# A change to a kernel

A Trainium2 kernel in raw Bass. Each change is traced through the code before it is run; then its result is given, and at the end why.

## The inputs

The reference program's inputs, by name, type and shape:

~~~text
x: float32 [128, 128, 128]
adj: float32 [128, 128]
L0_gnn_Wg0: float32 [128, 128]
L0_gnn_bg0: float32 [128]
L0_gnn_Wg1: float32 [128, 128]
L0_gnn_bg1: float32 [128]
L0_gnn_Wih: float32 [4, 512, 128]
L0_gnn_Whh: float32 [4, 512, 128]
L0_gnn_bih: float32 [4, 512]
L0_gnn_bhh: float32 [4, 512]
L1_gnn_W: float32 [128, 384]
L2_gnn_W1: float32 [256, 128]
L2_gnn_b1: float32 [256]
L2_gnn_g1: float32 [256]
L2_gnn_be1: float32 [256]
L2_gnn_W2: float32 [128, 256]
L2_gnn_b2: float32 [128]
L2_gnn_g2: float32 [128]
L2_gnn_be2: float32 [128]
L3_gnn_W: float32 [3, 128, 128]
L3_gnn_bias: float32 [128]
~~~

## The kernel

This version passes the check below. Parts that the changes do not touch are left out, as marked.

~~~python
from contextlib import ExitStack
import concourse.bass as bass
from concourse import mybir
ALU = mybir.AluOpType
ACT = mybir.ActivationFunctionType
AX = mybir.AxisListType
F32 = mybir.dt.float32
F32R = mybir.dt.float32r
BF16 = mybir.dt.bfloat16
P = 128
EPS = 1e-5
MASKED = -1e30
LANES = 3
LB = 8
LC = LB * P
HALF = LC // 2
GB = 4
# ... lines 18 to 24 stand in the diff
load_0 load_1 load_2 load_3 load_4 load_5 load_6 load_7 load_8 load_9 load_10 load_11 load_12 load_13 load_14
load_15
"""
PE_ORDER = """
gcn0_0 gcn0_1 gcn1_0 gcn1_1 gcn2_0 gcn2_1 gcn3_0 gcn3_1 lstm0_0 lstm1_0 lstm0_1 lstm1_1 gcn0_2 lstm2_0 gcn1_2
# ... lines 30 to 161 left out
def wait_if(eng, sem, value):
    if not (isinstance(value, int) and value <= 0):
        eng.wait_ge(sem, value)
def gnn_stack(nc, x_sbd, adj, adjT, Wg0, bg0, Wg1, bg1, WihT, WhhT, bih, bhh, Wqkv, W1T, b1, g1, be1,
              W2T, b2, g2, be2, W3, bias3, out_tbd):
    B = x_sbd.shape[1]
    UNITS = B // LB
    GROUPS = B // GB
    STEPS = lstm_steps()
# ... lines 171 to 179 left out
        for at, (what, n, unit) in enumerate(order):
            do(at, what, n, unit, unit % LANES, unit // LANES)
    def groups(eng, order, do, pairs=2):
        for head in range(2 * pairs):
            for what, part, late in order:
                if head >= late:
                    do(what, part, head - late, (head - late) % 2)
        with eng.Fori(pairs, GROUPS // 2) as i:
            for head in range(2):
                for what, part, late in order:
                    do(what, part, i * 2 + (head - late), (head - late) % 2)
        for head in range(GROUPS, GROUPS + max(late for _, _, late in order)):
            for what, part, late in order:
                if late > head - GROUPS:
                    do(what, part, head - late, (head - late) % 2)
# ... lines 195 to 208 left out
    with ctx:
        def sb(name, cols, dt=F32):
            return ctx.enter_context(nc.sbuf_tensor(name, [P, cols], dt))
        def sem(name):
            return ctx.enter_context(nc.semaphore(name))
        def lane_sems(name):
            return [sem(f"{name}_{s}") for s in range(LANES)]
        banks = ctx.enter_context(nc.psum_tensor("banks", [P, 8, 512], F32))
        xs_all = sb("x_all", B * P)
        consts = sb("consts", 1024)
        mask = sb("mask", GC, BF16)
        ident_bf = sb("ident_bf", P, BF16)
        class Area:
            def __init__(self, whole, at=0):
                self.whole, self.at = whole, at
            def take(self, cols):
                self.at += cols
                assert self.at <= self.whole.shape[1], (self.at, self.whole.shape)
                return self.whole[:, self.at - cols:self.at]
        def pair(pool, cols):
            return (pool.take(cols), pool.take(cols))
        def cut(hl, a, b):
            return (hl[0][:, a:b], hl[1][:, a:b])
        c = Area(consts)
        ident = c.take(P)
        out_bias = c.take(1)
        lstm_bias = c.take(SKIPS * 4)
        bias_parts = c.take(2 * SKIPS * 4)
        minus_half = c.take(2 * LB)
# ... lines 238 to 244 stand in the diff
        ones_sq = c.take(P)
        wqkv_r = pair(Area(sb("wqkv_rounded", 2 * 3 * P, F32R)), 3 * P)
        early = ExitStack()
        r = Area(early.enter_context(nc.sbuf_tensor("early_rounded", [P, LANES * 4 * LC + 2 * (7 * 4 + 3) * P + 4 * P],
                                                    F32R)))
        order = list(range(1, LANES)) + [0]
        mid_h = {lane: (pair(r, LC), pair(r, LC)) for lane in order}
# ... lines 252 to 273 left out
        w1_r = pair(kept_r, 2 * P)
        hatT_r = pair(kept_r, P)
        assert kept_r.whole.shape[1] + 14 * P <= (LANES - 1) * 4 * LC
        kept = Area(sb("kept_scratch", 14 * P + GROUPS * 18))
        raw2 = {"w1": kept.take(2 * P), "w2": kept.take(2 * P), "w3": kept.take(3 * P), "hatT": kept.take(P),
                "adjk": kept.take(3 * P)}
        nadj, nadjT, diag = kept.take(P), kept.take(P), kept.take(P)
        splits2 = [("w1", w1_r), ("hatT", hatT_r)]
        bn1_stats = kept.take(GROUPS * 2 * 6)
        bn2_stats = kept.take(GROUPS * 6)
# ... lines 284 to 298 stand in the diff
        mix_f = [f3.take(GB * 3 * P) for _ in range(2)]
        z_f, oT_f = f3.take(GC), f3.take(GC)
        y3 = [f3.take(GC) for _ in range(2)]
        y4 = [f3.take(GC) for _ in range(2)]
        x3_f = [f3.take(GC) for _ in range(4)]
        o_f = [f3.take(GC) for _ in range(2)]
        x2_back = [f3.take(GC) for _ in range(2)]
# ... lines 306 to 308 left out
        weights_in, lstm_weights_in, lstm_weights_lo = sem("weights_in"), sem("lstm_weights_in"), sem("lstm_weights_lo")
        late_weights_in = sem("late_weights_in")
        ident_zero, ident_one = sem("ident_zero"), sem("ident_one")
        weights_hi, weights_lo = sem("weights_hi"), sem("weights_lo")
        rowsum_product = sem("rowsum_product")
        rows_zero, rows_hi, rows_made, consts_made = sem("rows_zero"), sem("rows_hi"), sem("rows_made"), sem("consts_made")
        pow_ready = sem("pow_ready")
        ones_made = sem("ones_made")
# ... lines 317 to 331 left out
        def mm3(pe, out, wt, mv, start=True, stop=True):
            pe.matmul(out, wt[0], mv[0], start=start, stop=False)
            pe.matmul(out, wt[1], mv[0], start=False, stop=False)
            return pe.matmul(out, wt[0], mv[1], start=False, stop=stop)
        def each_batch(ap):
            return ap.unsqueeze(1).broadcast_to([P, LB // 2, P])
        def f32(ap):
            return ap.bitcast(F32)
        def by_batch(ap, n):
            return ap.rearrange("q (b t) -> q b t", b=n)
# ... lines 342 to 347 left out
        def turned(ap):
            return ap.rearrange("q (b t) -> q t b", b=LB // 2)
        def windows(ap, step):
            p, t, half, nw, _ = step
# ... lines 352 to 369 left out
        def ln_cols(s, nb):
            t = small[s]
            st = t[:, 0:6 * nb].rearrange("q (b k) -> q b k", k=6)
            rest = [t[:, 6 * LB + j * LB:6 * LB + j * LB + nb] for j in range(6)]
            return st, rest
        def ln_statistics(dve, y, s, nb, work, base, done, negate=False):
# ... lines 376 to 378 left out
            ins.then_inc(work, 1)
            dve.wait_ge(work, base + 1)
            nc.vector.tensor_tensor(d, st[:, :, 1], st[:, :, 4], ALU.subtract)
            nc.vector.scalar_tensor_tensor(out=m2, in0=st[:, :, 2], scalar=P * EPS, in1=st[:, :, 5],
                                           op0=ALU.add, op1=ALU.add).then_inc(work, 1)
            dve.wait_ge(work, base + 2)
            nc.vector.scalar_tensor_tensor(out=q, in0=d, scalar=0.25, in1=d, op0=ALU.mult, op1=ALU.mult)
            nc.vector.scalar_tensor_tensor(out=mean, in0=d, scalar=-0.5 if negate else 0.5, in1=st[:, :, 4],
                                           op0=ALU.mult, op1=ALU.subtract if negate else ALU.add).then_inc(work, 1)
            dve.wait_ge(work, base + 3)
            nc.vector.scalar_tensor_tensor(out=var, in0=m2, scalar=1.0 / P, in1=q,
                                           op0=ALU.mult, op1=ALU.add).then_inc(done, 1)
        def ln_moments(pool, s, nb, work, base, done):
            st, (d, m2, q, mean, var, half) = ln_cols(s, nb)
            pool.wait_ge(work, base + 1)
            nc.gpsimd.tensor_tensor(d, st[:, :, 1], st[:, :, 4], ALU.subtract)
            nc.gpsimd.tensor_tensor(m2, st[:, :, 2], st[:, :, 5], ALU.add).then_inc(work, 1)
            pool.wait_ge(work, base + 2)
            nc.gpsimd.tensor_tensor(half, d, minus_half[:, 0:nb], ALU.mult)
# ... lines 398 to 404 stand in the diff
            st, _ = ln_cols(s, nb)
            for b in range(nb):
                ins = nc.vector.bn_stats(st[:, b, :], y[:, b * P:(b + 1) * P])
            return ins
        def ln_rstd(s, nb):
            _, (_, _, _, _, var, rstd) = ln_cols(s, nb)
            return nc.gpsimd.tensor_tensor(rstd, var, minus_half[:, 0:nb], ALU.pow)
        def ln_apply(dst, y, s, nb):
            _, (_, _, _, mean, _, rstd) = ln_cols(s, nb)
            for b in range(nb):
                ins = nc.vector.tensor_scalar(dst[:, b * P:(b + 1) * P], y[:, b * P:(b + 1) * P],
                                              mean[:, b:b + 1], rstd[:, b:b + 1], ALU.subtract, ALU.mult)
            return ins
        def late_cols(u):
            t = late_small[:, u * 24 * GB:(u + 1) * 24 * GB]
# ... lines 420 to 435 stand in the diff
        late_hi, late_lo = sem("late_hi"), sem("late_lo")
        x2_hi, x2_lo, agg_sums, agg_kept, agg_hi, agg_lo = (sem("x2_hi"), sem("x2_lo"), sem("agg_sums"),
                                                            sem("agg_kept"), sem("agg_hi"), sem("agg_lo"))
        w1_sums, bn1_done = sem("w1_sums"), sem("bn1_done")
        bn_work_done, bn_var, bn_rstd = sem("bn_work_done"), sem("bn_var"), sem("bn_rstd")
        aggb_hi, aggb_lo, w1b_sums, hid_kept = sem("aggb_hi"), sem("aggb_lo"), sem("w1b_sums"), sem("hid_kept")
        w2_sums, z_kept, bn2_done = sem("w2_sums"), sem("z_kept"), sem("bn2_done")
        z_scaled, z_turned, y3_made, y4_made = sem("z_scaled"), sem("z_turned"), sem("y3_made"), sem("y4_made")
        late_work, late_var, late_rstd, shift4 = sem("late_work"), sem("late_var"), sem("late_rstd"), sem("shift4")
        x3_kept, mixed, mixes_kept = sem("x3_kept"), sem("mixed"), sem("mixes_kept")
        w3_sums, w3_kept, o_turned = sem("w3_sums"), sem("w3_kept"), sem("o_turned")
# ... lines 447 to 454 stand in the diff
            return xs_all[:, bass.ds(g * n, n)]
        def batches_of(unit):
            return slice(unit * LB, (unit + 1) * LB)
        block = ctx.enter_context(nc.Block())
        @block.sync
        def _(sp):
            def load(dst, src, sem=weights_in):
                sp.dma_start(dst, src).then_inc(sem, 16)
# ... lines 463 to 468 left out
            def do(at_event, what, n, unit, lane, rr):
# ... lines 470 to 476 left out
            for dst, src in ((raw2["w1"], W1T), (raw2["w2"], W2T), (raw2["w3"], W3), (nadj, adj), (nadjT, adjT)):
                sp.dma_start(dst, src).then_inc(late_weights_in, 16)
            sp.dma_start(out_bias, bias3.unsqueeze(1)).then_inc(late_weights_in, 16)
# ... lines 480 to 483 left out
            def rows(g):
# ... lines 485 to 512 left out
        def _(pool):
# ... lines 514 to 521 left out
            for n, (name, (hi, lo)) in enumerate(splits[:3]):
                pool.wait_ge(weights_hi, n + 1)
                nc.gpsimd.tensor_tensor(lo, raw[name], f32(hi), ALU.subtract).then_inc(weights_lo, 1)
            pool.wait_ge(pow_ready, 1)
            ORDER = order_of(POOL_ORDER)
            def do(at_event, what, n, unit, lane, rr):
# ... lines 528 to 531 left out
                if what == "cast":
                    src, dst, view = state_parts(n, lane)
                    pool.wait_ge(states[lane], rr * NSTEP + n + 1)
                    nc.gpsimd.tensor_copy(view(dst[0]), view(src)).then_inc(states_hi[lane], 1)
# ... lines 536 to 540 left out
            for k, (comp, sign) in enumerate(((ALU.is_equal, 1), (ALU.is_gt, 1), (ALU.is_gt, -1))):
                nc.gpsimd.affine_select(out=raw2["adjk"][:, k * P:(k + 1) * P], in_=nadjT, compare_op=comp, fill=0.0,
# ... lines 543 to 545 left out
            def do(what, part, g, place):
                if what == "copy":
                    wait_if(pool, x_turned, g)
                    nc.gpsimd.tensor_copy(xg, xcols(g)).then_inc(xg_copied, 1)
                    if isinstance(g, int) and g == 0:
                        prepare()
# ... lines 552 to 571 stand in the diff
            def split_late_weights():
# ... lines 573 to 579 stand in the diff
            pool.wait_ge(bn_var, 2)
            nc.gpsimd.tensor_tensor(bn_work[:, 8:9], bn_work[:, 6:7], minus_half[:, 0:1], ALU.pow)\
              .then_inc(bn_rstd, 1)
            def do(what, part, g, place):
                pool.wait_ge(late_var, g + 1)
                wait_if(pool, out_ready, g - 5)
                wait_if(pool, x3_kept, min(g - 1, GROUPS) if isinstance(g, int) else g - 1)
                _, _, _, mean, var, rstd = late_cols(place % 2)
                lo = GB if isinstance(g, int) and g >= GROUPS else 0
                hi = GB if isinstance(g, int) and g < 4 else 2 * GB
# ... lines 590 to 592 left out
                if hi == GB:
                    nc.gpsimd.memset(shift_cols[:, (place % 2) * GB:(place % 2) * GB + GB], 0.0).then_inc(shift4, 1)
                else:
                    nc.gpsimd.tensor_tensor(shift_cols[:, (place % 2) * GB:(place % 2) * GB + GB],
                                            mean[:, GB:2 * GB], rstd[:, GB:2 * GB], ALU.mult).then_inc(shift4, 1)
# ... lines 598 to 605 left out
        def _(act):
            def copy(dst, src):
                return nc.scalar.activation(dst, src, ACT.Copy)
# ... lines 609 to 625 left out
            def do(at_event, what, n, unit, lane, rr):
# ... lines 627 to 629 left out
                if what == "gcn":
                    for half in range(2):
                        cols = slice(half * HALF, (half + 1) * HALF)
# ... lines 633 to 642 left out
                if what == "gates":
                    step = STEPS[n]
                    cols = step_cols(step)
                    if n:
                        act.wait_ge(states[lane], rr * NSTEP + n)
                    for j, gate in enumerate(step[4]):
                        act.wait_ge(gate_sums[lane], rr * NGATE + gate_at[n] + j + 1)
                        at = (step[0] - 1) * 4 + gate
                        nc.scalar.activation(gate_f[lane][gate][:, 0:cols],
                                             bank(bank_set("lstm", n, unit), gate)[:, 0:cols],
                                             ACT.Tanh if gate == G else ACT.Sigmoid,
                                             bias=lstm_bias[:, at:at + 1]).then_inc(gates_open[lane], 1)
                if what == "tanh":
                    cols = step_cols(STEPS[n])
# ... lines 657 to 660 left out
            def do(what, part, g, place):
                if what == "turned":
                    act.wait_ge(x_turned, g + 1)
                    wait_if(act, v_sums, g)
                    copy(xT_r[0], banks[:, 4, :]).then_inc(xT_hi, 1)
                    if isinstance(g, int) and g == 1:
                        act.wait_ge(adjk_made, 3)
                        act.wait_ge(hat_turned, 1)
                        for name, (hi, _) in splits2:
# ... lines 670 to 706 stand in the diff
                for m in range(2):
                    act.wait_ge(w1b_sums, g * 2 + m + 1)
                    wait_if(act, w2_sums, g - 1)
                    nc.scalar.activation(hid_f[u][m], banks[:, 2 * u + m, :], ACT.Relu, bias=bn_work[:, 14 + m:15 + m],
                                         scale=bn_work[:, 10 + m:11 + m]).then_inc(hid_kept, 1)
            def second_sums(i, u):
                g = i * 2 + u
                act.wait_ge(w2_sums, g + 1)
                copy(xcols(g), banks[:, 4 + u, :]).then_inc(z_kept, 1)
# ... lines 716 to 728 left out
            def do(what, part, g, place):
                if what == "scaled":
                    wait_if(act, z_turned, g)
                    nc.scalar.activation(z_f, xcols(g), ACT.Identity, bias=bn_work[:, 14:15],
                                         scale=bn_work[:, 10:11]).then_inc(z_scaled, 1)
# ... lines 734 to 742 left out
                if what == "norm":
                    act.wait_ge(shift4, g + 5)
                    wait_if(act, out_stored[place % 2], (g - place % 2) * 8)
                    _, _, _, _, _, rstd = late_cols(place % 2)
                    for b in range(GB):
                        at = (place % 2) * GB + b
                        ins = nc.scalar.activation(o_f[place % 2][:, b * P:(b + 1) * P],
                                                   y4[place % 2][:, b * P:(b + 1) * P], ACT.Identity,
                                                   bias=shift_cols[:, at:at + 1], scale=rstd[:, GB + b:GB + b + 1])
                    ins.then_inc(out_ready, 1)
            late_groups(act, [("norm", 0, 6), ("sums", 0, 4), ("scaled", 0, 0), ("mixed", 0, 3), ("mixed", 1, 3), ("mixed", 2, 3),
                              ("mixed", 3, 3)], do)
        @block.vector
        def _(dve):
# ... lines 757 to 776 left out
            def do(at_event, what, n, unit, lane, rr):
                if what == "gcn":
                    for half in range(2):
                        cols = slice(half * HALF, (half + 1) * HALF)
# ... lines 781 to 795 left out
                if what == "cell":
                    step = STEPS[n]
                    p, t, _, _, gates = step
                    cols = step_cols(step)
# ... lines 800 to 812 left out
                if what == "hidden":
# ... lines 814 to 820 left out
                    nc.vector.tensor_tensor(view(src), like_windows(gate_f[lane][O], step),
                                            like_windows(gate_f[lane][G], step), ALU.mult).then_inc(states[lane], 1)
                if what == "low":
                    src, dst, view = state_parts(n, lane)
# ... lines 825 to 827 left out
                if what == "residual":
                    for half in range(2):
                        cols = slice(half * HALF, (half + 1) * HALF)
                        dve.wait_ge(h_turned[lane], rr * 2 + half + 1)
                        nc.vector.tensor_tensor(h_f[lane][:, cols], x_in[lane][:, cols],
                                                bank(bank_set(what, n, unit), half), ALU.add)\
# ... lines 834 to 836 left out
                    ln_statistics(dve, h_f[lane], lane, LB, norm_work[lane], rr * 5 + 2, variances[lane])
                if what == "norm":
                    dve.wait_ge(rstds[lane], rr + 1)
                    ln_apply(xcols(unit, LC), h_f[lane], lane, LB).then_inc(x1_kept[lane], 1)
# ... lines 841 to 848 stand in the diff
            nc.vector.tensor_tensor(nadjT, nadjT, ident, ALU.add).then_inc(hat_work_done, 1)
            dve.wait_ge(hat_work_done, 1)
            nc.vector.tensor_reduce(out=hat_work[:, 0:1], in_=nadj, axis=AX.X, op=ALU.add)
            nc.vector.tensor_reduce(out=hat_work[:, 1:2], in_=nadjT, axis=AX.X, op=ALU.add)
            nc.vector.tensor_tensor(diag, nadj, ident, ALU.mult).then_inc(hat_work_done, 1)
            dve.wait_ge(hat_work_done, 2)
            nc.vector.tensor_reduce(out=hat_work[:, 2:3], in_=diag, axis=AX.X, op=ALU.add)
            nc.vector.tensor_tensor(hat_work[:, 3:4], hat_work[:, 0:1], hat_work[:, 1:2], ALU.add)\
              .then_inc(hat_work_done, 1)
            dve.wait_ge(hat_work_done, 3)
            nc.vector.tensor_tensor(hat_work[:, 4:5], hat_work[:, 3:4], hat_work[:, 2:3], ALU.subtract)\
              .then_inc(hat_work_done, 1)
            def do(what, part, g, place):
# ... lines 862 to 936 stand in the diff
                ins = nc.vector.bn_aggr(bn_work[:, 2 * m:2 * m + 2], bn1_v[:, m, :, :].rearrange("q g k -> q (g k)"))
            ins.then_inc(bn_work_done, 1)
            dve.wait_ge(bn_work_done, 1)
            mv = bn_work[:, 0:4].rearrange("q (m k) -> q m k", k=2)
            nc.vector.tensor_tensor(bn_work[:, 4:6], mv[:, :, 0], bn_cols[:, 0:2], ALU.add).then_inc(bn_work_done, 1)
            nc.vector.tensor_scalar(bn_work[:, 6:8], mv[:, :, 1], EPS, None, ALU.add).then_inc(bn_var, 1)
            dve.wait_ge(bn_work_done, 2)
            nc.vector.tensor_tensor(bn_work[:, 12:14], bn_cols[:, 0:2], bn_work[:, 4:6], ALU.subtract)\
# ... lines 945 to 954 left out
            def agg_parts(i, u):
                g = i * 2 + u
                wait_if(dve, w1b_sums, (g - 2) * 2 + 2)
                nc.vector.tensor_copy(agg_r[u][0], xcols(g)).then_inc(aggb_hi, 1)
                dve.wait_ge(aggb_hi, g + 1)
                nc.vector.tensor_tensor(agg_r[u][1], xcols(g), f32(agg_r[u][0]), ALU.subtract).then_inc(aggb_lo, 1)
            def second_stats(i, u):
# ... lines 962 to 964 left out
                dst = bn2_stats[:, at:at + 6] if isinstance(at, int) else bn2_stats[:, bass.ds(at, 6)]
# ... lines 966 to 996 left out
            def statistics(k, third, fourth, place):
                st, d, m2, mean, var, _ = late_cols(place % 2)
                lo, hi = (0 if third else GB), (2 * GB if fourth else GB)
                d, m2, mean, var = (col[:, lo:hi] for col in (d, m2, mean, var))
                st = st[:, lo:hi, :]
# ... lines 1002 to 1016 left out
            def add_third(g, place):
                st = late_cols(place % 2)[0]
# ... lines 1019 to 1028 left out
            def add_fourth(g, place):
                st = late_cols(place % 2)[0]
# ... lines 1031 to 1037 left out
            def norm_third(g, place):
                _, _, _, mean, _, rstd = late_cols(place % 2)
# ... lines 1040 to 1066 left out
        def _(pe):
# ... lines 1068 to 1086 left out
            def do(at_event, what, n, unit, lane, rr):
# ... lines 1088 to 1136 left out
                if what == "residual":
                    banks_free(at_event)
                    pe.wait_ge(states[lane], rr * NSTEP + NSTEP)
                    for half in range(2):
                        for b in range(LB // 2):
                            state = batch_major(h_f[lane], half)[:, b, :]
                            ins = pe.transpose(bank(banks_of, half)[:, b * P:(b + 1) * P], state, ident)
                        ins.then_inc(h_turned[lane], 1)
# ... lines 1145 to 1245 stand in the diff
                pe.wait_ge(aggb_lo, g + 1)
                for m in range(2):
                    wait_if(pe, hid_kept, (g - 2) * 2 + m + 1)
                    mm3(pe, banks[:, 2 * u + m, :], cut(w1_r, m * P, (m + 1) * P), agg_r[u]).then_inc(w1b_sums, 1)
# ... lines 1250 to 1271 left out
            pe.wait_ge(bn2_done, GROUPS)
            pe.wait_ge(z_kept, GROUPS)
            def do(what, part, g, place):
# ... lines 1275 to 1337 left out
~~~

## The check

Each version is built for the chip and then run in the instruction-level simulator with its race detector on. The run must end, and the outputs must be finite and agree with the reference within bounds. A version can fail by a data race, a semaphore race, a deadlock, NaN or inf, wrong values, a read of memory that it has not written, or a refusal by the build. The simulator fills memory that was never written with NaN and refuses most reads of bytes that still belong to an earlier tile.

## Change 1, to the kernel above

~~~diff
--- before.py
+++ after.py
@@ -18,7 +18,6 @@
 GC = GB * P
 HEADS = 4
 DH = P // HEADS
-VW = 2 * DH
 SKIPS = 4
 I, F, G, O = range(4)
 SP_ORDER = """
@@ -238,7 +237,6 @@
         bn_cols = c.take(16)
         bn_work = c.take(32)
         small = [c.take(6 * LB + 6 * LB) for _ in range(LANES)]
-        rden = c.take(GB * HEADS)
         maxes = c.take(GB * HEADS)
         shift_cols = c.take(2 * GB)
         hat_work = c.take(8)
@@ -284,15 +282,16 @@
         x2_r = pair(kept_r, GC)
         agg_r = [pair(kept_r, GC) for _ in range(2)]
         mid = ExitStack()
-        rm = Area(mid.enter_context(nc.sbuf_tensor("attention_rounded", [P, 20 * GC], F32R)))
-        xT_r, q_r = pair(rm, GC), pair(rm, GC)
-        kd_r = [pair(rm, HEADS * GC) for _ in range(2)]
-        fm = Area(mid.enter_context(nc.sbuf_tensor("attention_scratch", [P, 18 * GC], F32)))
+        rm = Area(mid.enter_context(nc.sbuf_tensor("attention_rounded", [P, 2 * GC], F32R)))
+        xT_r = pair(rm, GC)
+        fm = Area(mid.enter_context(nc.sbuf_tensor("attention_scratch", [P, 17 * GC], F32)))
         xg = fm.take(GC)
-        prob = [fm.take(HEADS * P) for _ in range(GB)]
+        q_f, k_f = fm.take(GC), fm.take(GC)
+        prob = [fm.take(2 * HEADS * P) for _ in range(2)]
         probT = [fm.take(HEADS * P) for _ in range(GB)]
-        vals = [fm.take(GB * HEADS * VW) for _ in range(2)]
-        attT = [fm.take(GC) for _ in range(2)]
+        vals = [fm.take(GB * HEADS * DH) for _ in range(2)]
+        attT = fm.take(GC)
+        dens = [fm.take(2 * P) for _ in range(2)]
         y_f, x2_f = fm.take(GC), fm.take(GC)
         mid.close()
         f3 = Area(sb("late_scratch", 21 * GC))
@@ -398,7 +397,7 @@
             nc.gpsimd.tensor_scalar(m2, m2, 1.0 / P, EPS, ALU.mult, ALU.add).then_inc(work, 1)
             pool.wait_ge(work, base + 3)
             nc.gpsimd.tensor_tensor(q, half, half, ALU.mult)
-            nc.gpsimd.tensor_tensor(mean, st[:, :, 4], half, ALU.subtract).then_inc(work, 1)
+            nc.gpsimd.tensor_tensor(mean, half, st[:, :, 4], ALU.subtract).then_inc(work, 1)
             pool.wait_ge(work, base + 4)
             nc.gpsimd.tensor_tensor(var, m2, q, ALU.add).then_inc(done, 1)
         def ln_sums(y, s, nb):
@@ -420,16 +419,15 @@
             st = t[:, 0:12 * GB].rearrange("q (b k) -> q b k", k=6)
             return [st] + [t[:, (12 + 2 * j) * GB:(14 + 2 * j) * GB] for j in range(5)]
         xg_copied, x_turned, xT_hi, xT_lo = sem("xg_copied"), sem("x_turned"), sem("xT_hi"), sem("xT_lo")
-        k_sums, k_hi, k_lo, q_sums, q_hi, q_lo = (sem("k_sums"), sem("k_hi"), sem("k_lo"), sem("q_sums"),
-                                                  sem("q_hi"), sem("q_lo"))
-        v_sums, v_kept, v_ones, k_zeros, k0_zeros = (sem("v_sums"), sem("v_kept"), sem("v_ones"), sem("k_zeros"),
-                                                    sem("k0_zeros"))
+        k_sums, k_kept, q_sums, q_kept = sem("k_sums"), sem("k_kept"), sem("q_sums"), sem("q_kept")
+        v_sums, v_kept = sem("v_sums"), sem("v_kept")
         scores, row_max, shifted, exps = sem("scores"), sem("row_max"), sem("shifted"), sem("exps")
         prob_turned, probT_kept, attended = sem("prob_turned"), sem("probT_kept"), sem("attended")
         y_sums = sem("y_sums")
-        att_kept, att_turned = sem("att_kept"), sem("att_turned")
+        inverted, divided, att_turned = sem("inverted"), sem("divided"), sem("att_turned")
         att_work, var2, rstd2, x2_kept = sem("att_work"), sem("var2"), sem("rstd2"), sem("x2_kept")
-        ATT_WORK = 6
+        shift2 = sem("shift2")
+        ATT_WORK = 4
         hat_work_done, hat_pow, hat_product, hat_turned = (sem("hat_work_done"), sem("hat_pow"),
                                                            sem("hat_product"), sem("hat_turned"))
         adjk_made = sem("adjk_made")
@@ -447,8 +445,8 @@
         x2_stored, x2_loaded = sem("x2_stored"), [sem(f"x2_loaded_{u}") for u in range(2)]
         out_ready, out_stored = sem("out_ready"), [sem(f"out_stored_{u}") for u in range(2)]
         NCONV, NLSTM = 5, 6
-        def key_block(ap, h):
-            return ap.rearrange("q (b h j) -> q b h j", b=GB, h=HEADS)[h * DH:(h + 1) * DH, :, h, :]
+        def heads_of(ap):
+            return ap.rearrange("q (h b j) -> q h b j", h=HEADS, b=GB // 2)
         def xcols(g, n=GC):
             if isinstance(g, int):
                 return xs_all[:, g * n:(g + 1) * n]
@@ -552,20 +550,16 @@
                     if isinstance(g, int) and g == 1:
                         split_late_weights()
                 if what == "rstd":
-                    ln_moments(pool, 0, GB, att_work, g * ATT_WORK + 2, var2)
+                    ln_moments(pool, 0, GB, att_work, g * ATT_WORK, var2)
                     pool.wait_ge(var2, g + 1)
                     ln_rstd(0, GB).then_inc(rstd2, 1)
-                if what == "add":
-                    pool.wait_ge(att_work, g * ATT_WORK + 2)
-                    nc.gpsimd.tensor_tensor(y_f, y_f, xcols(g), ALU.add).then_inc(y_sums, 1)
+                    pool.wait_ge(rstd2, g + 1)
+                    _, (_, _, _, mean, _, rstd) = ln_cols(0, GB)
+                    nc.gpsimd.tensor_tensor(shift_cols[:, 0:GB], mean, rstd, ALU.mult).then_inc(shift2, 1)
                 if what == "x2_low":
                     pool.wait_ge(x2_hi, g + 1)
                     nc.gpsimd.tensor_tensor(x2_r[1], x2_f, f32(x2_r[0]), ALU.subtract).then_inc(x2_lo, 1)
             def prepare():
-                for part in kd_r[1]:
-                    nc.gpsimd.memset(f32(part), 0.0).then_inc(k_zeros, 1)
-                for v in vals:
-                    nc.gpsimd.memset(v, 1.0).then_inc(v_ones, 1)
                 pool.wait_ge(hat_work_done, 4)
                 nc.gpsimd.tensor_tensor(hat_work[:, 5:6], hat_work[:, 4:5], minus_half[:, 0:1], ALU.pow)\
                   .then_inc(hat_pow, 1)
@@ -573,7 +567,7 @@
                 for n, (name, (hi, lo)) in enumerate(splits2):
                     pool.wait_ge(late_hi, n + 1)
                     nc.gpsimd.tensor_tensor(lo, raw2[name], f32(hi), ALU.subtract).then_inc(late_lo, 1)
-            groups(pool, [("add", 0, 3), ("rstd", 0, 3), ("copy", 0, 0), ("x2_low", 0, 3)], do, pairs=3)
+            groups(pool, [("copy", 0, 0), ("rstd", 0, 3), ("x2_low", 0, 3)], do, pairs=3)
             pool.wait_ge(bn_var, 1)
             nc.gpsimd.tensor_tensor(bn_work[:, 8:10], bn_work[:, 6:8], minus_half[:, 0:2], ALU.pow)\
               .then_inc(bn_rstd, 1)
@@ -670,37 +664,44 @@
                             copy(hi, raw2[name]).then_inc(late_hi, 1)
                 if what == "keys":
                     act.wait_ge(k_sums, g + 1)
-                    if isinstance(g, int) and g < 2:
-                        act.wait_ge(k_zeros if g else k0_zeros, 2)
-                    wait_if(act, scores, (g - 1) * GB)
-                    for h in range(HEADS):
-                        copy(key_block(kd_r[place][0], h), by_batch(banks[h * DH:(h + 1) * DH, 4, :], GB))\
-                            .then_inc(k_hi, 1)
+                    wait_if(act, scores, g)
+                    copy(k_f, banks[:, 4, :]).then_inc(k_kept, 1)
                 if what == "queries":
                     act.wait_ge(q_sums, g + 1)
-                    wait_if(act, scores, g * GB)
-                    nc.scalar.activation(q_r[0], banks[:, 5, :], ACT.Copy, scale=DH ** -0.5).then_inc(q_hi, 1)
+                    wait_if(act, scores, g)
+                    nc.scalar.activation(q_f, banks[:, 5, :], ACT.Copy, scale=DH ** -0.5).then_inc(q_kept, 1)
+                if what == "values":
+                    act.wait_ge(v_sums, g + 1)
+                    wait_if(act, attended, (g - 1) * GB)
+                    copy(vals[place], banks[:, 6, :]).then_inc(v_kept, 1)
                 if what == "exp":
-                    act.wait_ge(shifted, g * GB + part + 1)
+                    act.wait_ge(shifted, g * 2 + part + 1)
                     nc.scalar.activation(prob[part], prob[part], ACT.Exp).then_inc(exps, 1)
                 if what == "probT":
                     act.wait_ge(prob_turned, g * GB + part + 1)
                     wait_if(act, attended, (g - 1) * GB + part + 1)
-                    copy(probT[part], banks[:, 2 + part % 2, :]).then_inc(probT_kept, 1)
-                if what == "attended":
-                    act.wait_ge(attended, g * GB + GB)
-                    for j in range(2):
-                        copy(attT[j], banks[:, 6 + j, :]).then_inc(att_kept, 1)
+                    copy(probT[part], banks[:, 6, :]).then_inc(probT_kept, 1)
+                if what == "norm":
+                    act.wait_ge(shift2, g + 1)
+                    wait_if(act, x2_lo, g)
+                    wait_if(act, x2_stored, g * 16)
+                    _, (_, _, _, _, _, rstd) = ln_cols(0, GB)
+                    for b in range(GB):
+                        ins = nc.scalar.activation(x2_f[:, b * P:(b + 1) * P], y_f[:, b * P:(b + 1) * P], ACT.Identity,
+                                                   bias=shift_cols[:, b:b + 1], scale=rstd[:, b:b + 1])
+                    ins.then_inc(x2_kept, 1)
                 if what == "round":
                     act.wait_ge(x2_kept, g + 1)
                     wait_if(act, agg_sums, g)
                     copy(x2_r[0], x2_f).then_inc(x2_hi, 1)
                 if what == "aggregated":
                     act.wait_ge(agg_sums, g + 1)
-                    wait_if(act, w1_sums, g * 2)
-                    copy(agg_r[0][0], banks[:, 4, :]).then_inc(agg_hi, 1)
+                    wait_if(act, w1_sums, (g - 1) * 2)
+                    copy(agg_r[place][0], banks[:, 4, :]).then_inc(agg_hi, 1)
                     copy(xcols(g), banks[:, 4, :]).then_inc(agg_kept, 1)
-            groups(act, [("turned", 0, 2), ("exp", 2, 3), ("probT", 0, 3), ("keys", 0, 2), ("probT", 1, 3), ("probT", 2, 3), ("exp", 3, 3), ("queries", 0, 2), ("probT", 3, 3), ("round", 0, 4), ("attended", 0, 3), ("exp", 0, 2), ("exp", 1, 2), ("aggregated", 0, 4)], do, pairs=3)
+            groups(act, [("keys", 0, 1), ("queries", 0, 1), ("exp", 0, 2), ("values", 0, 1), ("turned", 0, 0), ("probT", 0, 2),
+                         ("probT", 1, 2), ("exp", 1, 2), ("probT", 2, 2), ("aggregated", 0, 4), ("probT", 3, 2),
+                         ("norm", 0, 3), ("round", 0, 3)], do, pairs=3)
             act.wait_ge(bn_work_done, 6)
             def hidden(i, u):
                 g = i * 2 + u
@@ -841,8 +842,6 @@
             cycles(ORDER, do)
             for lane in range(LANES):
                 dve.wait_ge(x1_kept[lane], units_of(lane))
-            for part in kd_r[0]:
-                nc.vector.memset(f32(part), 0.0).then_inc(k0_zeros, 1)
             dve.wait_ge(late_weights_in, 16 * LATE)
             dve.wait_ge(adjk_made, 3)
             nc.vector.tensor_tensor(nadj, nadj, ident, ALU.add)
@@ -862,75 +861,47 @@
                 if what == "turned":
                     dve.wait_ge(xT_hi, g + 1)
                     nc.vector.tensor_tensor(xT_r[1], banks[:, 4, :], f32(xT_r[0]), ALU.subtract).then_inc(xT_lo, 1)
-                if what == "keys":
-                    dve.wait_ge(k_hi, g * HEADS + HEADS)
-                    for h in range(HEADS):
-                        hi, lo = (key_block(kd_r[place][j], h) for j in range(2))
-                        ins = nc.vector.tensor_tensor(lo, by_batch(banks[h * DH:(h + 1) * DH, 4, :], GB), f32(hi),
-                                                      ALU.subtract)
-                    ins.then_inc(k_lo, 1)
-                if what == "queries":
-                    dve.wait_ge(q_hi, g + 1)
-                    nc.vector.scalar_tensor_tensor(out=q_r[1], in0=banks[:, 5, :], scalar=DH ** -0.5, in1=f32(q_r[0]),
-                                                   op0=ALU.mult, op1=ALU.subtract).then_inc(q_lo, 1)
-                    if isinstance(g, int) and g == 0:
-                        finish_hat()
-                if what == "values":
-                    dve.wait_ge(v_sums, g + 1)
-                    if isinstance(g, int) and g == 0:
-                        dve.wait_ge(v_ones, 2)
-                    wait_if(dve, attended, (g - 1) * GB)
-                    nc.vector.tensor_copy(vals[place].rearrange("q (n d) -> q n d", d=VW)[:, :, 0:DH],
-                                          banks[:, 5, :].rearrange("q (n d) -> q n d", d=DH)).then_inc(v_kept, 1)
                 if what == "soft":
-                    dve.wait_ge(scores, g * GB + part + 1)
-                    score = banks[:, part % 2, :].rearrange("q (h j) -> q h j", h=HEADS)
-                    largest = maxes[:, part * HEADS:(part + 1) * HEADS]
+                    dve.wait_ge(scores, g + 1)
+                    score = banks[:, 0:HEADS, part * 2 * P:(part + 1) * 2 * P].rearrange("q h (b j) -> q h b j", b=GB // 2)
+                    n = GB // 2 * HEADS
+                    largest = maxes[:, part * n:(part + 1) * n].rearrange("q (h b) -> q h b", h=HEADS)
                     nc.vector.tensor_reduce(out=largest, in_=score, axis=AX.X, op=ALU.max).then_inc(row_max, 1)
-                    dve.wait_ge(row_max, g * GB + part + 1)
-                    wait_if(dve, prob_turned, (g - 1) * GB + part + 1)
-                    nc.vector.tensor_tensor(prob[part].rearrange("q (h j) -> q h j", h=HEADS), score,
-                                            largest.unsqueeze(2).broadcast_to([P, HEADS, P]),
+                    dve.wait_ge(row_max, g * 2 + part + 1)
+                    wait_if(dve, prob_turned, (g - 1) * GB + 2 * part + 2)
+                    nc.vector.tensor_tensor(heads_of(prob[part]), score,
+                                            largest.unsqueeze(3).broadcast_to([P, HEADS, GB // 2, P]),
                                             ALU.subtract).then_inc(shifted, 1)
                 if what == "divide":
+                    dve.wait_ge(attended, g * GB + 2 * part + 2)
+                    wait_if(dve, att_turned, g)
+                    nc.vector.reciprocal(dens[part], banks[:, 7, 2 * P:4 * P]).then_inc(inverted, 1)
+                    dve.wait_ge(inverted, g * 2 + part + 1)
+                    nc.vector.tensor_tensor(attT[:, part * 2 * P:(part + 1) * 2 * P], banks[:, 7, 0:2 * P],
+                                            dens[part], ALU.mult).then_inc(divided, 1)
+                if what == "add":
                     dve.wait_ge(att_turned, g + 1)
-                    n = GB * HEADS // 2
-                    outs = [banks[:, 6 + j, :].rearrange("q (b h d) -> q b h d", b=GB, h=2) for j in range(2)]
-                    dens = [rden[:, j * n:(j + 1) * n].rearrange("q (b h) -> q b h", h=2) for j in range(2)]
-                    for j in range(2):
-                        ins = nc.vector.reciprocal(dens[j].unsqueeze(3), outs[j][:, :, :, DH:DH + 1])
-                    ins.then_inc(att_work, 1)
-                    dve.wait_ge(att_work, g * ATT_WORK + 1)
-                    for j in range(2):
-                        dst = y_f.rearrange("q (b k h d) -> q b k h d", b=GB, k=2, h=2)[:, :, j, :, :]
-                        ins = nc.vector.tensor_tensor(dst, outs[j][:, :, :, 0:DH],
-                                                      dens[j].unsqueeze(3).broadcast_to([P, GB, 2, DH]), ALU.mult)
-                    ins.then_inc(att_work, 1)
-                if what == "add":
+                    wait_if(dve, x2_kept, g)
+                    nc.vector.tensor_tensor(y_f, banks[:, 7, :], xcols(g), ALU.add).then_inc(y_sums, 1)
                     dve.wait_ge(y_sums, g + 1)
                     ln_sums(y_f, 0, GB).then_inc(att_work, 1)
-                if what == "norm":
-                    dve.wait_ge(rstd2, g + 1)
-                    wait_if(dve, x2_lo, g)
-                    wait_if(dve, x2_stored, g * 16)
-                    ln_apply(x2_f, y_f, 0, GB).then_inc(x2_kept, 1)
                 if what == "agg_low":
                     dve.wait_ge(agg_kept, g + 1)
-                    nc.vector.tensor_tensor(agg_r[0][1], banks[:, 4, :], f32(agg_r[0][0]), ALU.subtract)\
+                    nc.vector.tensor_tensor(agg_r[place][1], banks[:, 4, :], f32(agg_r[place][0]), ALU.subtract)\
                       .then_inc(agg_lo, 1)
                 if what == "stats":
                     dve.wait_ge(w1_sums, g * 2 + part + 1)
                     at = part * GROUPS * 6 + g * 6
                     dst = bn1_stats[:, at:at + 6] if isinstance(at, int) else bn1_stats[:, bass.ds(at, 6)]
                     nc.vector.bn_stats(dst, banks[:, 5, :]).then_inc(bn1_done, 1)
-            def finish_hat():
-                dve.wait_ge(hat_pow, 1)
-                nc.vector.tensor_scalar(diag, ident, hat_work[:, 5:6], None, ALU.mult).then_inc(hat_work_done, 1)
-                nc.vector.tensor_scalar(nadjT, nadjT, hat_work[:, 5:6], None, ALU.mult).then_inc(hat_work_done, 1)
-                dve.wait_ge(hat_work_done, 6)
-                dve.wait_ge(hat_product, 1)
-                nc.vector.tensor_tensor(raw2["hatT"], nadjT, banks[:, 0, 0:P], ALU.mult).then_inc(hat_turned, 1)
-            groups(dve, [("queries", 0, 1), ("norm", 0, 3), ("soft", 0, 1), ("soft", 1, 1), ("stats", 1, 4), ("soft", 2, 1), ("agg_low", 0, 3), ("divide", 0, 2), ("values", 0, 1), ("turned", 0, 0), ("soft", 3, 1), ("add", 0, 2), ("stats", 0, 3), ("keys", 0, 0)], do, pairs=3)
+            dve.wait_ge(hat_pow, 1)
+            nc.vector.tensor_scalar(diag, ident, hat_work[:, 5:6], None, ALU.mult).then_inc(hat_work_done, 1)
+            nc.vector.tensor_scalar(nadjT, nadjT, hat_work[:, 5:6], None, ALU.mult).then_inc(hat_work_done, 1)
+            dve.wait_ge(hat_work_done, 6)
+            dve.wait_ge(hat_product, 1)
+            nc.vector.tensor_tensor(raw2["hatT"], nadjT, banks[:, 0, 0:P], ALU.mult).then_inc(hat_turned, 1)
+            groups(dve, [("divide", 1, 3), ("soft", 0, 2), ("add", 0, 3), ("soft", 1, 2), ("stats", 0, 5), ("turned", 0, 0),
+                         ("divide", 0, 2), ("agg_low", 0, 4), ("stats", 1, 5)], do, pairs=3)
             bn1_v = bn1_stats.rearrange("q (m g k) -> q m g k", m=2, k=6)
             dve.wait_ge(bn1_done, 2 * GROUPS)
             for m in range(2):
@@ -1145,101 +1116,95 @@
             cycles(ORDER, do)
             for lane in range(LANES):
                 pe.wait_ge(x1_kept[lane], units_of(lane))
-            ATTENTION = [("score", 1, 1), ("first", 1, 4), ("score", 2, 1), ("aggregate", 0, 3), ("attended", 0, 2), ("values", 0, 1), ("turn", 0, 0), ("probT", 0, 1), ("score", 3, 1), ("keys", 0, 0), ("first", 0, 3), ("attend", 0, 1), ("probT", 1, 1), ("probT", 2, 1), ("queries", 0, 0), ("attend", 1, 1), ("probT", 3, 1), ("attend", 2, 1), ("attend", 3, 1), ("score", 0, 0)]
-            BANK = {"turn": 4, "keys": 4, "aggregate": 4, "queries": 5, "values": 5, "first": 5}
-            LEFT = {"turn": xT_lo, "keys": k_lo, "aggregate": agg_lo, "queries": q_lo, "values": v_kept,
-                    "first": bn1_done}
-            def bank_free(what, part, g):
-                at = [v[0:2] for v in ATTENTION].index((what, part))
-                behind = ATTENTION[at][2]
-                for _ in range(8 * len(ATTENTION)):
-                    at -= 1
-                    if at < 0:
-                        at, behind = at + len(ATTENTION), behind - 1
-                    user, half, late = ATTENTION[at]
-                    if BANK.get(user) != BANK[what]:
-                        continue
-                    before = g + (behind - late)
-                    if isinstance(before, int) and not 0 <= before < GROUPS:
-                        continue
-                    pe.wait_ge(LEFT[user], before * 2 + (half + 1) if user == "first" else before + 1)
-                    return
+            pe.wait_ge(hat_work_done, 5)
+            pe.wait_ge(ones_made, 1)
+            pe.matmul(banks[:, 0, 0:P], ones_sq, diag, start=True, stop=True).then_inc(hat_product, 1)
+            def upto(g):
+                return min(g, GROUPS) if isinstance(g, int) else g
             def do(what, part, g, place):
                 if what == "turn":
                     pe.wait_ge(xg_copied, g + 1)
-                    bank_free(what, part, g)
+                    wait_if(pe, k_kept, g)
                     for b in range(GB):
                         ins = pe.transpose(banks[:, 4, b * P:(b + 1) * P], xg[:, b * P:(b + 1) * P], ident)
                     ins.then_inc(x_turned, 1)
                 if what == "keys":
                     pe.wait_ge(xT_lo, g + 1)
-                    bank_free(what, part, g)
+                    wait_if(pe, agg_lo, g - 3)
                     mm3(pe, banks[:, 4, :], cut(wqkv_r, P, 2 * P), xT_r).then_inc(k_sums, 1)
                 if what == "queries":
-                    pe.wait_ge(xT_lo, g + 1)
-                    bank_free(what, part, g)
+                    wait_if(pe, bn1_done, (g - 4) * 2)
                     mm3(pe, banks[:, 5, :], cut(wqkv_r, 0, P), xT_r).then_inc(q_sums, 1)
-                    if isinstance(g, int) and g == 0:
-                        pe.wait_ge(hat_work_done, 5)
-                        pe.wait_ge(ones_made, 1)
-                        pe.matmul(banks[:, 0, 0:P], ones_sq, diag, start=True, stop=True).then_inc(hat_product, 1)
                 if what == "values":
-                    bank_free(what, part, g)
+                    wait_if(pe, probT_kept, (g - 1) * GB)
                     for b in range(GB):
-                        ins = mm3(pe, banks[:, 5, b * P:(b + 1) * P], cut(xT_r, b * P, (b + 1) * P),
+                        ins = mm3(pe, banks[:, 6, b * P:(b + 1) * P], cut(xT_r, b * P, (b + 1) * P),
                                   cut(wqkv_r, 2 * P, 3 * P))
                     ins.then_inc(v_sums, 1)
-                if what == "score":
+                if what == "scores":
+                    if isinstance(g, int) and g == 0:
+                        pe.wait_ge(hat_turned, 1)
+                    wait_if(pe, shifted, g * 2)
+                    for h in range(HEADS):
+                        pe.matmul(banks[:, h, :], ident_bf[:, :], mask[:, :], start=True, stop=False)
+                    pe.wait_ge(k_kept, g + 1)
+                    pe.wait_ge(q_kept, g + 1)
+                    for b in range(GB):
+                        for h in range(HEADS):
+                            rows, cols = slice(h * DH, (h + 1) * DH), slice(b * P, (b + 1) * P)
+                            ins = pe.matmul(banks[:, h, cols], q_f[rows, cols], k_f[rows, cols], start=False,
+                                            stop=b == GB - 1)
+                    ins.then_inc(scores, 1)
+                if what == "probT":
+                    pe.wait_ge(exps, g * 2 + part // 2 + 1)
                     if part == 0:
-                        if isinstance(g, int) and g == 0:
-                            pe.wait_ge(hat_turned, 1)
-                        pe.wait_ge(k_lo, g + 1)
-                        pe.wait_ge(q_lo, g + 1)
-                    wait_if(pe, shifted, g * GB + part - 1)
-                    out = banks[:, part % 2, :]
-                    keys = kd_r[place]
-                    at = part * HEADS * P
-                    pe.matmul(out, ident_bf[:, :], mask[:, :], start=True, stop=False)
-                    mm3(pe, out, cut(q_r, part * P, (part + 1) * P), cut(keys, at, at + HEADS * P), start=False)\
-                        .then_inc(scores, 1)
-                if what == "probT":
-                    pe.wait_ge(exps, g * GB + part + 1)
-                    wait_if(pe, probT_kept, g * GB + part - 1)
+                        pe.wait_ge(v_kept, upto(g + 2))
+                    else:
+                        pe.wait_ge(probT_kept, g * GB + part)
                     for h in range(HEADS):
-                        ins = pe.transpose(banks[:, 2 + part % 2, h * P:(h + 1) * P],
-                                           prob[part][:, h * P:(h + 1) * P], ident)
+                        ins = pe.transpose(banks[:, 6, h * P:(h + 1) * P], heads_of(prob[part // 2])[:, h, part % 2, :],
+                                           ident)
                     ins.then_inc(prob_turned, 1)
                 if what == "attend":
                     if part == 0:
-                        pe.wait_ge(v_kept, g + 1)
-                        wait_if(pe, att_work, (g - 1) * ATT_WORK + 2)
+                        wait_if(pe, y_sums, g)
+                    if part == 2:
+                        pe.wait_ge(divided, g * 2 + 1)
                     pe.wait_ge(probT_kept, g * GB + part + 1)
+                    at = (part % 2) * P
                     for h in range(HEADS):
-                        at, rows = (part * HEADS + h) * VW, (h % 2) * VW
-                        ins = pe.matmul(banks[rows:rows + VW, 6 + h // 2, part * P:(part + 1) * P],
-                                        vals[place][:, at:at + VW], probT[part][:, h * P:(h + 1) * P],
-                                        start=True, stop=True)
+                        rows, of = slice(h * DH, (h + 1) * DH), (part * HEADS + h) * DH
+                        pe.matmul(banks[rows, 7, at:at + P], vals[place][:, of:of + DH],
+                                  probT[part][:, h * P:(h + 1) * P], start=True, stop=True)
+                    for h in range(HEADS):
+                        rows = slice(h * DH, (h + 1) * DH)
+                        ins = pe.matmul(banks[rows, 7, 2 * P + at:3 * P + at], ones_sq[:, 0:DH],
+                                        probT[part][:, h * P:(h + 1) * P], start=True, stop=True)
                     ins.then_inc(attended, 1)
-                if what == "attended":
-                    pe.wait_ge(att_kept, g * 2 + 2)
-                    for j in range(2):
-                        for b in range(GB):
-                            ins = pe.transpose(banks[:, 6 + j, b * P:(b + 1) * P], attT[j][:, b * P:(b + 1) * P],
-                                               ident)
+                if what == "back":
+                    pe.wait_ge(divided, g * 2 + 2)
+                    for b in range(GB):
+                        ins = pe.transpose(banks[:, 7, b * P:(b + 1) * P], attT[:, b * P:(b + 1) * P], ident)
                     ins.then_inc(att_turned, 1)
                 if what == "aggregate":
                     if isinstance(g, int) and g == 0:
                         pe.wait_ge(late_lo, len(splits2))
                     pe.wait_ge(x2_lo, g + 1)
-                    bank_free(what, part, g)
+                    pe.wait_ge(xT_lo, upto(g + 5))
                     for b in range(GB):
                         ins = mm3(pe, banks[:, 4, b * P:(b + 1) * P], cut(x2_r, b * P, (b + 1) * P), hatT_r)
                     ins.then_inc(agg_sums, 1)
                 if what == "first":
-                    pe.wait_ge(agg_lo, g + 1)
-                    bank_free(what, part, g)
-                    mm3(pe, banks[:, 5, :], cut(w1_r, part * P, (part + 1) * P), agg_r[0]).then_inc(w1_sums, 1)
-            groups(pe, ATTENTION, do, pairs=3)
+                    if part == 0:
+                        pe.wait_ge(agg_lo, g + 1)
+                        pe.wait_ge(q_kept, upto(g + 5))
+                    else:
+                        pe.wait_ge(bn1_done, g * 2 + 1)
+                    mm3(pe, banks[:, 5, :], cut(w1_r, part * P, (part + 1) * P), agg_r[place]).then_inc(w1_sums, 1)
+            groups(pe, [("scores", 0, 2), ("back", 0, 3), ("keys", 0, 1), ("queries", 0, 1), ("values", 0, 1),
+                        ("turn", 0, 0), ("probT", 0, 2), ("first", 0, 5), ("probT", 1, 2), ("aggregate", 0, 4),
+                        ("attend", 0, 2), ("attend", 1, 2), ("probT", 2, 2), ("first", 1, 5), ("probT", 3, 2),
+                        ("attend", 2, 2), ("attend", 3, 2)], do, pairs=3)
             pe.wait_ge(bn1_done, 2 * GROUPS)
             def first_again(i, u):
                 g = i * 2 + u
~~~

### Trace

1. The diff, in order.
 - `VW` and `rden` are removed.
 - `rm` shrinks to 2*GC. `fm` becomes 17*GC, with `q_f`, `k_f`, two `prob`, single `attT`, and `dens`.
 - `ln_moments` now yields a negated mean.
 - Semaphores: `k_kept`, `q_kept`, `inverted`, `divided`, `shift2` are new; `ATT_WORK` is 4.
 - Pool: `add` and the memsets go; `shift_cols` is made.
 - ACT: whole-bank copies of keys, queries and values; `norm` moves here; `agg_r[place]`.
 - DVE: `soft` takes two batches at a time; new `divide` and `add`; the hat code moves before `groups`.
 - PE: `bank_free` is replaced by hand-written waits; fp32 scores go to banks 0-3, probabilities and values to bank 6, outputs to bank 7; `aggregate` gets late 4 and `first` late 5.

2. Space. In units of GC = 512, `fm` takes xg 1, q and k 2, prob 4, probT 4, vals 2, attT 1, dens 1, y and x2 2. That sums to 17. `rm` takes one pair, 2. Both fit, and both are smaller than before.

3. Moments. `half` is -0.5*d, so `half - st4` is the negated mean. `var` uses half squared and is unchanged. `shift_cols` = -mean*rstd is the right bias for the ACT `norm`. The `att_work` increments are `ln_sums` 1, then 2, 3 and 4 in `ln_moments`, which matches `ATT_WORK = 4` with base g*4. Pool rewrites `shift_cols` only after `ln_sums(g)`, which follows `wait_if(dve, x2_kept, g)`, so the previous `norm` has read it.

4. Hat start. DVE waits `hat_pow`, makes `diag` (count 5) and `nadjT` (6). PE waits 5 and `ones_made`, then writes bank 0. DVE reads it and increments `hat_turned`. `scores` for g = 0 waits for that. Pool reaches `prepare()` after copy 0, which needs nothing from PE's groups. No cycle.

5. Scores legality. `q_f[rows, cols]` starts at 0, 32, 64 or 96, which the Trainium skill's TensorE page allows as row tiles. Head h always writes bank h, so different 32-row tiles do not share a bank. Each bank's mask matmul has `start=True` and the score matmuls add disjoint columns. `wait_if(pe, shifted, g * 2)` covers reuse of banks 0-3. Outputs in bank 7 at rows h*32 are single-matmul groups.

6. Bank 7. `attend` 2 waits `divided` 2g+1, `back` waits 2g+2, `add` waits `att_turned`, and `attend` 0 of the next group waits `y_sums` g+1. Does head h cycle? `back(h-3)` needs `divide` 1 of h-3, first in DVE's head h, which needs attends from PE's head h-1. It does not.

7. Bank 6. `values(1)` at head 2 has `wait_if(pe, probT_kept, 0)`, which is no wait. Is `values(0)` copied? Keys(1) earlier on PE waits `xT_lo >= 2`, which needs ACT `turned(1)`, placed after ACT `values(0)` in head 1. Later, `probT` 0 waits `v_kept` upto(g+2). At head GROUPS+1 that clamps to GROUPS, but `attend` 3 of the group before already waited for `probT_kept` of all four parts. Ordered.

8. Bank 4. At head h: keys(h-1) waits `agg_lo >= h-4`, turn(h) waits `k_kept >= h`, aggregate(h-4) waits `xT_lo >= h+1`. In the epilogue at head GROUPS no turn intervenes and `upto` gives only `xT_lo >= GROUPS`. Is the keys bank drained? `first` 0 stands earlier and waits `q_kept >= GROUPS`; ACT copies keys before queries. Later heads have `first` 0 waiting for `agg_lo` of the previous aggregate. Closed.

9. Bank 5, steady state. At head h: queries(h-1) waits `bn1_done >= 2(h-5)`, which covers `first` of group h-6. `first` 0 of h-5 waits `q_kept >= h`; `first` 1 waits `bn1_done` 2g+1. Ordered.

10. Bank 5, epilogue, with G = GROUPS. Queries stop after head G, and `upto` clamps `q_kept` to G, already reached. So what orders `first` 0 of one group behind `stats` 1 of the group before?
 - Head G+1: `first` 0 of G-4 must follow `stats` 1 of G-5 (DVE's last item at head G). PE first ran `back(G-2)`, waiting `divided >= 2G-2`, from `divide` 1 at the start of DVE's head G+1. DVE is strict FIFO by the Trainium skill's TensorE page, so this is ordered.
 - Head G+2: `back(G-1)` waits `divided >= 2G`, from DVE's head G+2, after `stats` 1 of G-4. Ordered.
 - Head G+3: `back` has late 3 and 3 > 3 is false, so it is absent. PE's list is `first` 0 of G-2, aggregate G-1, `first` 1 of G-2. The first item waits only `agg_lo >= G-1` and `q_kept >= G`.

11. Who gives `agg_lo` = G-1? DVE `agg_low(G-2)`, late 4, at head G+2. DVE's order there is divide 1, add, stats 0 of G-3, agg_low of G-2, then `("stats", 1, 5)` of G-3. The increment comes before that last item. PE's `first` 1 of G-3, in bank 5, waited just `bn1_done >= 2(G-3)+1`. After it PE can write `mm3(pe, banks[:, 5, :], ...)` for G-2 while `nc.vector.bn_stats(dst, banks[:, 5, :])` for G-3 is unread or being read.

12. Does another path close it? ACT `aggregated(G-2)` waits `w1_sums` 2(G-3), which says nothing of `stats` 1 of G-3. The `x2_lo` wait is on aggregate, after this `first`. The `bn1_done` wait stands only in the `else` branch, for part 1, after part 0 has written. Head G+4 repeats it: `first` 0 of G-1 waits `agg_lo >= G`, from DVE head G+3, ahead of `stats` 1 of G-2. Nothing orders either pair.

13. Remaining reuse. `agg_r[place]` waits `w1_sums` (g-1)*2, enough for two slots. `q_f` and `k_f` wait `scores` g. `xT_r` waits `v_sums` g. `prob` waits `prob_turned`. `x2_f` waits `x2_lo` and `x2_stored`. These hold.

14. Weighing. Layout, arithmetic and the steady loop hold, and no cycle of waits appeared. The fault is in the last two heads: a PE write and a VectorE read of bank 5 with no order between them. The Trainium skill's PSUM page calls such an overlap in one bank and quadrant a collision. The absent order does not depend on timing, so the race detector is expected to report it. Values could also be wrong, but the race should be met first.

Verdict before the run: it fails with a data race (chance of passing: 6 in 100).

### Result

The version failed with a data race.

~~~text
PsumBankConflict: PSUM bank conflict (core 0): PE WRITE(banks) and the earlier DVE READ(banks) both use PSUM bank 5, partitions 0-31, and nothing orders them: the earlier instruction is DVE instruction #1764 and engine PE is only synchronized with DVE instructions through #1763.
Prior Instruction I-6440 : DVE BNStats wait:S[w1_sums]>=60 out=[dt.float32@kept_scratch_set+2158:[[2368, 128], [1, 6]]] in=[dt.float32@banks_set+2560:[[4096, 128], [1, 512]]]  update:S[bn1_done]++1
Current Instruction I-13440 :  PE Matmult wait:S[q_kept]>=32 out=[dt.float32@banks_set+2560:[[4096, 128], [1, 512]]] in=[dt.float32r@kept_rounded_set+1792:[[3840, 128], [1, 512]], dt.float32r@kept_rounded_set:[[3840, 128], [1, 128]]] start_tensor_calc=True stop_tensor_calc=False tile_size=(128, 128) tile_position=(0, 0) 
~~~

## Trying a fix

Steps 10 to 12 found this. With `GROUPS` 32, `w1_sums` >= 60 marks DVE's `stats` 1 of group 29; PE's matmul waiting `q_kept` >= 32 is `first` 0 of group 30. The repair must make it await `bn1_done` at twice its group.

~~~diff
--- before.py
+++ after.py
@@ -1198,4 +1198,5 @@
                     if part == 0:
                         pe.wait_ge(agg_lo, g + 1)
+                        wait_if(pe, bn1_done, g * 2)
                         pe.wait_ge(q_kept, upto(g + 5))
                     else:
~~~

The count `2g` needs both statistics of group `g - 1`, whose matmuls PE issued a head earlier, so no cycle arises. In the steady loop `queries` of group `g + 4` already awaited it. Further `bn1_done` increments depend on this matmul, so none races. Banks 4, 6 and 7 stay ordered in the last heads. The risk is a later fault, such as in the reused scratch of the left-out late phase, or wrong values. Chance of passing: 84 in 100.

The patched version passed the check.

The run confirms that the one wait closes the reported pair and that no fault behind it fails the check; the patched version was not run on a chip. The patch cures the fault and keeps all of the change. It gives up only the unsafe overlap in the last two heads. The same line holds group 31 behind `stats` 1 of group 30, so no other place needs mending.

## Why change 1 failed

The deciding rule is the one on the Trainium skill's PSUM page: two engines that use one bank and quadrant must be ordered. Before the change `bank_free` supplied that order: it skipped users outside `GROUPS` and waited on the semaphore of the last real one, `bn1_done` after a `first`. A chip would be harmed when the two overlap, by a collision error and wrong data, or by statistics taken from the next product.

The trace in hindsight. The forecast was right, by the true cause. Steps 10 to 12 decided it, and step 11's "The increment comes before that last item" is what the message's instruction numbers show. The run confirms that nothing transitive closed head 35. The patched version adds no wait on banks 4, 6 or 7, so its pass also bears out the orders of steps 6 to 8 in the simulator. The second pair in step 12 was never reported, since the failing run stopped at the first; by the code it was open too, and the patched line makes it wait for `bn1_done` 62.

To carry over. When a bank's reuse is ordered by a wait that stands in another stage, or by that stage's semaphore with a clamped count, check each drain head after that stage has ended: find which wait still follows the last reader, and compare it with that reader's place in its engine's order.
